# A change to a kernel

A Trainium2 kernel in raw Bass. Each change is traced through the code before it is run; then its result is given, and at the end why.

## The inputs

From the reference program:

~~~python
kernel_name = 'mk_conv_attn_hybrid_d2_conv_nchw256_r4_00a84d'
~~~

The reference program's inputs, by name, type and shape:

~~~text
x: float32 [4, 64, 16, 16]
L0_conv_Wg: float32 [32, 64]
L0_conv_bg: float32 [32]
L0_conv_Wt: float32 [32, 64]
L0_conv_bt: float32 [32]
L0_conv_Wp: float32 [32, 64]
L0_conv_bp: float32 [32]
L0_conv_Wo: float32 [64, 32]
L0_conv_bo: float32 [64]
L1_attn_W_attn: float32 [64, 192]
L1_attn_W_proj: float32 [64, 64]
L1_ffn_Wr: float32 [64, 8]
L1_ffn_br: float32 [8]
L1_ffn_W1: float32 [8, 64, 64]
L1_ffn_b1: float32 [8, 64]
L1_ffn_g1: float32 [8, 64]
L1_ffn_be1: float32 [8, 64]
L1_ffn_m1: float32 [8, 64]
L1_ffn_v1: float32 [8, 64]
L1_ffn_W2: float32 [8, 64, 64]
L1_ffn_b2: float32 [8, 64]
L1_ffn_g2: float32 [8, 64]
L1_ffn_be2: float32 [8, 64]
L1_ffn_m2: float32 [8, 64]
L1_ffn_v2: float32 [8, 64]
L1_ffn_Wo: float32 [8, 64, 64]
L1_ffn_bo: float32 [8, 64]
~~~

## The kernel

This version passes the check below. Parts that the changes do not touch are left out, as marked.

~~~python
from contextlib import ExitStack
import numpy as np
import concourse.bass as bass
from concourse import mybir
F32 = mybir.dt.float32
F32R = mybir.dt.float32r
BF16 = mybir.dt.bfloat16
ALU = mybir.AluOpType
ACT = mybir.ActivationFunctionType
X = mybir.AxisListType.X
P = 128
MASKED = -3.0e38
EPS_LN = 1e-5
EPS_BN = 1e-3
SHAPES = dict(B=4, C=64, CI=32, E=8)
ROWS = {"conv": SHAPES["C"] + 1}
ROLE_THETA, ROLE_PHI, ROLE_Q, ROLE_K = range(4)
PACKS = {
    "conv": (("th4", 256), ("vx", 129), ("g", 65), ("woT", 64)),
    "ident": (("ident", 128), ("roles", 4), ("experts", 8)),
    "attn": (("qk", 256), ("v", 64), ("proj", 64), ("causal", 128), ("bn", 40)),
    "ffn": (("w1", 512), ("w2", 512), ("wo", 256), ("wr", 8), ("br", 8), ("bo", 128)),
}
def columns(pack):
    at, start = {}, 0
    for name, n in PACKS[pack]:
        at[name] = slice(start, start + n)
        start += n
    return at, start
def laid_out(inputs):
    w = {n: np.asarray(inputs[n]) for n in inputs}
    C, CI, E = SHAPES["C"], SHAPES["CI"], SHAPES["E"]
# ... lines 33 to 37 left out
    B, N = w["x"].shape[0], w["x"].shape[2] * w["x"].shape[3]
# ... lines 39 to 45 left out
    e = np.arange(E)
    v["experts"][:] = p[:, None] % E == np.where(e // 2 % 2, e ^ 1, e)
    v = packs["conv"][1]
    for i, n in enumerate("tp"):
# ... lines 50 to 65 left out
    v["proj"][0:C, :] = w["L1_attn_W_proj"]
    v["causal"][:] = np.where(p[None, :] > p[:, None], MASKED, 0.0)
    for i in range(2):
        for j, n in enumerate(("g", "b", "m", "v", "be")):
# ... lines 70 to 88 left out
def conv_attention_moe(nc, a):
    B, C, H, W = a["out"].shape
    N = H * W
    CI, E = SHAPES["CI"], SHAPES["E"]
    NB = N // P
    HEADS, HS = 4, C // 4
    PAIRS = E * C // P
    assert (B, C, N, CI, NB, E, PAIRS) == (4, 64, 256, 32, 2, 8, 4)
    SB = 2
    HW = 2 * HS
    CX = 2 * C + 1
    with ExitStack() as ctx:
        def sb(name, shape, dt=F32):
            return ctx.enter_context(nc.sbuf_tensor(name, shape, dt))
        def ps(name, shape):
            return ctx.enter_context(nc.psum_tensor(name, shape, F32))
        def sem(name):
            return ctx.enter_context(nc.semaphore(name))
# ... lines 107 to 126 left out
        causal_bf = sb("causal_bf", [P, P], BF16)
        ones_r = sb("ones_r", [P, P], F32R)
        ones_f = sb("ones_f", [P, P])
        bn_var = sb("bn_var", [P, 2, PAIRS])
# ... lines 131 to 139 left out
        def per_batch(name, shape, dt=F32):
            return [sb(f"{name}{b}", shape, dt) for b in range(B)]
        def two(name, shape, dt=F32):
            return [sb(f"{name}{i}", shape, dt) for i in range(2)] * (B // 2)
        x1 = sb("x1", [C + 1, B, N])
        f_tmp = per_batch("f_tmp", [P, 2, N], F32R)
        th_s = per_batch("th_s", [P, N], F32R)
        ph_s = per_batch("ph_s", [P, N], F32R)
        vx = per_batch("vx", [P, NB, CX])
        m1 = per_batch("m1", [P, NB])
        diag1 = per_batch("diag1", [P, NB, P], F32R)
        p1 = per_batch("p1", [P, NB, N])
        r1 = per_batch("r1", [P, NB])
        t1 = per_batch("t1", [P, NB, C])
# ... lines 154 to 179 left out
        gwT = sb("gwT", [2 * E, N], F32R)
        cw = sb("cw", [P, N])
        h2 = sb("h2", [P, PAIRS, B * N])
        o_sb = sb("o_sb", [P, B // SB, N])
        A = ps("A", [P, 3, 512])
        PR = [ps(f"PR{i}", [P, 512]) for i in range(2)]
        Q = [ps(f"Q{i}", [P, 512]) for i in range(2)]
        M = ps("M", [P, 512])
        sums = [A[:, 2, 0:N], M[:, N:2 * N]]
        pv1 = [A[:, (b + 1) % 2, 0:NB * (C + 1)].rearrange("p (n c) -> p n c", n=NB) for b in range(B)]
        vps = Q[0][:, 0:NB * C]
        pv2 = M[:, N:2 * N]
        uT = M[:, 0:N]
        yTps = M[0:C, N:2 * N]
        x_in = [sem(f"x_in{i}") for i in range(2)]
        conv_in, ident_in, attn_in, ffn_in, out_done = map(
            sem, ("conv_in", "ident_in", "attn_in", "ffn_in", "out_done"))
        warm_ok = sem("warm_ok")
        filled = sem("filled")
        v_const = sem("v_const")
        vx_w, vxw_ok = sem("vx_w"), sem("vxw_ok")
        bn_step, bn_pow, wr_ok, sel_ok = map(sem, ("bn_step", "bn_pow", "wr_ok", "sel_ok"))
        f_ps, vx_ps, f_rnd, f_split, vx_ok = map(sem, ("f_ps", "vx_ps", "f_rnd", "f_split", "vx_ok"))
        s1_ps, m1_ok, d1_ok, s1t_ps, p1_ok, pv1_ps, r1_ok, t1_ok = map(
            sem, ("s1_ps", "m1_ok", "d1_ok", "s1t_ps", "p1_ok", "pv1_ps", "r1_ok", "t1_ok"))
        for i, l in enumerate(ln):
            for n in ("stats", "aggr", "eps", "pow", "xs", "T", "TT"):
                l["s_" + n] = sem(f"ln{i}_s_{n}")
        q_ps, k_ps, v_ps, q_rnd, k_rnd, k_split, q_ok, k_ok, v_ok = map(
            sem, ("q_ps", "k_ps", "v_ps", "q_rnd", "k_rnd", "k_split", "q_ok", "k_ok", "v_ok"))
        s2a_ps, s2b_ps, m2_ok, d2a_ok, d2b_ok, s2t_ps, p2_ok = map(
            sem, ("s2a_ps", "s2b_ps", "m2_ok", "d2a_ok", "d2b_ok", "s2t_ps", "p2_ok"))
        pv2_ps, u_ok, uT_ps, r2_ok, y2_ok, yT_ps, y_ok, pj_ps, t2_ok = map(
            sem, ("pv2_ps", "u_ok", "uT_ps", "r2_ok", "y2_ok", "yT_ps", "y_ok", "pj_ps", "t2_ok"))
        rows_done = sem("rows_done")
        layer_ps, relu_ok = ([sem(f"{name}{s}") for s in range(3)] for name in ("layer_ps", "relu_ok"))
        aff_ok = [sem(f"aff_ok{s}") for s in range(2)]
        xsum_ok = sem("xsum_ok")
        g_ps, g_step, g_exp, g_ok, gT_ps, gT_ok, wb_ps, cw_ps, cw_ok = map(
            sem, ("g_ps", "g_step", "g_exp", "g_ok", "gT_ps", "gT_ok", "wb_ps", "cw_ps", "cw_ok"))
        gated, l3_ps, o_ok = map(sem, ("gated", "l3_ps", "o_ok"))
        FILL = {"loads": 10, 1: 1, 2: 1}
        CONV_STEPS = 4
        KEYS_ON_PE = 1
        ATTN_SLOT = {4: 4, 5: 5, 5.1: 5, 5.2: 5, 5.3: 5, 5.5: 6, 5.6: 6, 6: 7, 6.1: 7, 6.2: 7, 7: 8, 7.1: 8, 8: 9, 8.1: 9, 8.15: 9, 9.9: 10, 8.2: 9,
                     8.25: 9, 9: 10, 9.1: 10, 10: 11, 10.2: 11}
        FFN_SLOT = {11.0: 13, 11.1: 13, 11.2: 14, 11.3: 15, 12.0: 16, 12.1: 16, 12.2: 16, 12.3: 16, 13.0: 16}
        FFN_PIECES = {11.0: (0, 0, 0), 11.1: (0, 0, 1), 11.2: (0, 0, 2), 11.3: (0, 0, 3),
                      12.0: (0, 1, 0), 12.1: (0, 1, 1), 12.2: (0, 1, 2), 12.3: (0, 1, 3), 13.0: (1, 0, 0)}
        SLOTS = 1 + ATTN_SLOT[10] + 2 * (B - 1)
        def slot_of(step, b):
            if step in FFN_SLOT:
                return FFN_SLOT[step] if b == 0 else None
            if step in (0.9, 1):
                return b + 1 if (b < 2) == (step == 1) else None
            if step in (10, 10.2) and (b == 2) != (step == 10.2):
                return None
            if step in (8.15, 8.25, 9.9) and b < B - 1:
                return None
            if step < CONV_STEPS:
                return int(step) + b
            return ATTN_SLOT[step] + 2 * b
        def schedule(*order):
            for slot in range(SLOTS):
                for step in order:
                    for b in range(B):
                        if slot_of(step, b) == slot:
                            yield step, b
        def diagonal(engine, out, m):
            n = m.shape[1]
            return engine.tensor_tensor(out, neg_ident[:, :].unsqueeze(1).to_broadcast([P, n, P]),
                                        m.unsqueeze(2).to_broadcast([P, n, P]), ALU.mult)
        def own_columns(v2_b, start):
            return v2_b[:, :, :, start:start + HS]
        SETS = [(0, 1), (2,), (3,)]
        SCORE_BANKS = [A[:, i, :] for i in range(2)]
        LAYER_BANKS = {(0, 0): (PR, PR), (0, 1): (SCORE_BANKS, PR), (1, 0): (SCORE_BANKS, PR), (1, 1): (SCORE_BANKS, PR),
                       (2, 0): (Q, PR), (2, 1): (Q, PR)}
        AFFINE = {0: (1, 3), 1: (0, 1), 2: ()}
        def order_of(s, i, q):
            return 2 * PAIRS // 2 * (q // 2) + 2 * i + q % 2 if s == 2 else PAIRS * i + q
        def layer(s, i, q):
            return order_of(s, i, q), LAYER_BANKS[s, i][q // 2][q % 2][:, 0:len(SETS[s]) * N]
        def finished(s, i, q):
            if i and q in AFFINE[s]:
                return aff_ok[s], AFFINE[s].index(q) + 1
            if s == 2:
                return relu_ok[s], order_of(s, i, q) + 1
            return relu_ok[s], PAIRS * i + len([p for p in range(q + 1) if not (i and p in AFFINE[s])])
        def columns_of(s):
            return slice(SETS[s][0] * N, (SETS[s][-1] + 1) * N)
        block = ctx.enter_context(nc.Block())
        @block.sync
        def _(sp):
            sp.dma_start(x1[:, 0, :], a["x1"][:, 0, :]).then_inc(x_in[0], 16)
            sp.dma_start(x1[:, 1:B, :], a["x1"][:, 1:B, :]).then_inc(x_in[1], 16)
            sp.dma_start(packs["attn"][:, :], a["pack_attn"]).then_inc(attn_in, 16)
            sp.dma_start(packs["ffn"][:, :], a["pack_ffn"]).then_inc(ffn_in, 16)
            ov = a["out"].rearrange("(s t) c h w -> s (t c) (h w)", t=SB)
            for s in range(B // SB):
                sp.wait_ge(o_ok, s + 1)
                sp.dma_start(ov[s], o_sb[:, s, :]).then_inc(out_done, 16)
            sp.wait_ge(out_done, 16 * (B // SB))
        @block.gpsimd
        def _(pool):
            pool.memset(ones_f[:, :], 1.0).then_inc(filled, 1)
            pool.memset(half[:, :], -0.5).then_inc(filled, 1)
            for i in range(2):
                pool.memset(own_columns(v2[i], HS), 1.0).then_inc(filled, 1)
            def root(i, b):
                pool.wait_ge(ln[i]["s_eps"], b + 1)
                pool.tensor_tensor(ln[i]["rs"][b][:, :], ln[i]["var"][b][:, :], half[:, 0:NB],
                                   ALU.pow).then_inc(ln[i]["s_pow"], 1)
            for step, b in schedule(9, 6, 10, 10.2, 7, 3, 0.9, 1):
                if step in (0.9, 1):
                    if b == 0:
                        pool.wait_ge(v_const, 2)
                        pool.wait_ge(filled, 2)
                    pool.wait_ge(m1_ok, b + 1)
                    diagonal(pool, diag1[b][:, :, :], m1[b][:, :]).then_inc(d1_ok, 1)
                if step == 3:
                    root(0, b)
                if step == 7 and b == 0:
                    pool.wait_ge(bn_step, 1)
# ... lines 304 to 313 left out
                if step in (10, 10.2) and 0 < b < B - 1:
                    pool.wait_ge(ln[1]["s_TT"], b + 1)
                    if b > 1:
                        pool.wait_ge(xsum_ok, b - 1)
                    first = (x2T[:, 0, :] if b == 1 else xsum[b - 2][:, :])
                    pool.tensor_tensor(xsum[b - 1][:, :], first, x2T[:, b, :],
                                       ALU.add).then_inc(xsum_ok, 1)
        @block.scalar
        def _(act):
            act.dma_start(packs["conv"][:, :], a["pack_conv"]).then_inc(conv_in, 16)
            act.dma_start(packs["ident"][:, :], a["pack_ident"]).then_inc(ident_in, 16)
            def copy(out, in_):
                return act.activation(out, in_, ACT.Copy)
            act.wait_ge(vx_w, 1)
            copy(conv_vx[:, 0:C], Q[1][0:C + 1, 0:C]).then_inc(vxw_ok, 1)
            def relu(s, i, q):
                n, bank = layer(s, i, q)
                out = (h2 if i else h1)[:, q, columns_of(s)]
                act.wait_ge(layer_ps[s], n + 1)
                act.activation(out, bank, ACT.Relu, bias=bn_c[:, i, q:q + 1],
                               scale=bn_s[:, i, q:q + 1]).then_inc(relu_ok[s], 1)
            def xT_copy(i, b, out, bank):
                act.wait_ge(ln[i]["s_T"], b + 1)
                copy(out, bank[:, 0:N]).then_inc(ln[i]["s_TT"], 1)
            for step, b in schedule(8, 10.2, 11.3, 0, 0.1, 2, 5.1, 5.2, 10, 8.2, 5, 11.0, 11.1, 5.6, 7, 11.2, 12.0, 12.2, 4):
                if step == 0:
                    act.wait_ge(f_ps, b + 1)
                    copy(f_tmp[b][:, :, :], Q[b % 2][:, :].rearrange("p (t n) -> p t n", t=2)).then_inc(f_rnd, 1)
                if step == 0.1:
                    act.wait_ge(vx_ps, b + 1)
                    copy(vx[b][:, :, :], PR[0][:, 0:NB * CX].rearrange("p (n c) -> p n c", n=NB)).then_inc(vx_ok, 1)
                if step == 2:
                    act.wait_ge(s1t_ps, b + 1)
                    act.activation(p1[b][:, :, :], Q[(b + 1) % 2][:, :].rearrange("p (n i) -> p n i", n=NB),
                                   ACT.Exp).then_inc(p1_ok, 1)
                if step == 4:
                    xT_copy(0, b, xT[b][:, :], Q[1] if b else PR[1])
                if step == 5:
                    act.wait_ge(v_ps, b + 1)
                    act.wait_ge(filled, 3 + b % 2)
                    if b > 1:
                        act.wait_ge(pv2_ps, b - 1)
                    copy(own_columns(v2[b], 0), vps.rearrange("p (n h d) -> p n h d", n=NB, h=HEADS)).then_inc(v_ok, 1)
                if step == 5.1:
                    if b > 1:
                        act.wait_ge(q_ok, b - 1)
                    act.wait_ge(q_ps, b + 1)
                    copy(qk_tmp[b][:, 0, :], PR[0][:, :]).then_inc(q_rnd, 1)
                if step == 5.2:
                    if b > 1:
                        act.wait_ge(k_ok, b - 1)
                    act.wait_ge(k_ps, b + 1)
                    copy(qk_tmp[b][:, 1, :], PR[1][:, :]).then_inc(k_rnd, 1)
                if step == 5.6 and b < KEYS_ON_PE:
                    act.wait_ge(k_split, b + 1)
                    copy(k_s[b][:, :, :].rearrange("p g n -> p (g n)"), PR[1][:, :]).then_inc(k_ok, 1)
                if step == 7:
                    if b > 1:
# ... lines 372 to 409 left out
        def _(v):
            def mul_add(out, in0, scalar, in1):
                return v.scalar_tensor_tensor(out=out, in0=in0, scalar=scalar, in1=in1, op0=ALU.mult, op1=ALU.add)
            v.memset(warm[:, :], 0.0).then_inc(warm_ok, 1)
            v.memset(ones_r[:, :].bitcast(F32), 1.0).then_inc(v_const, 1)
            v.wait_ge(ident_in, 16)
            v.tensor_scalar(neg_ident[:, :], ident, -1.0, None, ALU.mult).then_inc(v_const, 1)
            v.tensor_copy(ident_bf[:, :], ident).then_inc(v_const, 1)
            v.tensor_scalar(minus_hi[:, :], ident, role[ROLE_K], None, ALU.mult).then_inc(v_const, 1)
            def mask_constant():
                v.wait_ge(attn_in, 16)
                v.tensor_copy(causal_bf[:, :], packs["attn.causal"]).then_inc(v_const, 1)
            def norm_parameters(part):
                g, bb, m, var, be = (bn[:, :, j, :] for j in range(5))
                if part == 0:
                    v.wait_ge(attn_in, 16)
                    v.tensor_scalar(bn_var[:, :, :], var, EPS_BN, None, ALU.add).then_inc(bn_step, 1)
                    v.tensor_tensor(bn_d[:, :, :], bb, m, ALU.subtract).then_inc(bn_step, 1)
                    return
                v.wait_ge(bn_pow, 1)
                v.tensor_tensor(bn_s[:, :, :], g, bn_rs[:, :, :], ALU.mult).then_inc(bn_step, 1)
# ... lines 431 to 434 left out
            def expert_weights():
                v.wait_ge(ffn_in, 16)
                v.tensor_copy(pair_sel[:, :, :], packs["ident.experts"][0:2 * E, :].unsqueeze(2).to_broadcast([2 * E, E, C]))\
                    .then_inc(sel_ok, 1)
                v.tensor_scalar(wr4[:, :], wr, 1.0 / B, None, ALU.mult).then_inc(wr_ok, 1)
            def layer_norm(i, b, t, ready):
                l = ln[i]
                v.wait_ge(ready, b + 1)
                for n in range(NB):
                    v.bn_stats(l["st"][b][:, n, :], t[:, n, :]).then_inc(l["s_stats"], 1)
                for n in range(NB):
                    v.wait_ge(l["s_stats"], NB * b + n + 1)
                    v.bn_aggr(l["mv"][b][:, n, :], l["st"][b][:, n, :]).then_inc(l["s_aggr"], 1)
                v.wait_ge(l["s_aggr"], NB * (b + 1))
                v.tensor_scalar(l["var"][b][:, :], l["mv"][b][:, :, 1], EPS_LN, None, ALU.add).then_inc(l["s_eps"], 1)
            def affine(s, i, q):
                n, bank = layer(s, i, q)
                v.wait_ge(layer_ps[s], n + 1)
                v.wait_ge(bn_step, 5)
                v.tensor_scalar(h2[:, q, columns_of(s)], bank, bn_s[:, i, q:q + 1], bn_c[:, i, q:q + 1], ALU.mult,
                                ALU.add).then_inc(aff_ok[s], 1)
            def normed(i, b, t):
                l = ln[i]
                v.wait_ge(l["s_pow"], b + 1)
                for n in range(NB):
                    v.tensor_scalar(l["xs"][b][:, n, :, :], t[:, n, :].unsqueeze(1).to_broadcast([P, 2, C]),
                                    l["mv"][b][:, n, 0:1], l["rs"][b][:, n:n + 1],
                                    ALU.subtract, ALU.mult).then_inc(l["s_xs"], 1)
            for step, b in schedule(6, 8.1, 6.1, 6.2, 0.9, 1, 3, 0, 5.1, 5.3, 3.1, 9, 12.1, 9.1, 12.3, 8, 7, 2):
                if step == 0:
                    v.wait_ge(f_rnd, b + 1)
                    for i, (out, r) in enumerate(((th_s, ROLE_THETA), (ph_s, ROLE_PHI))):
                        mul_add(out[b][:, :], f_tmp[b][:, i, :].bitcast(F32), role[r],
                                Q[b % 2][:, i * N:(i + 1) * N]).then_inc(f_split, 1)
                if step in (0.9, 1):
                    v.wait_ge(s1_ps, b + 1)
                    v.tensor_reduce(m1[b][:, :], A[:, b % 2, :].rearrange("p (n j) -> p n j", n=NB), X,
                                    ALU.max).then_inc(m1_ok, 1)
                if step == 2 and b == 0:
                    mask_constant()
                    norm_parameters(0)
                if step == 3:
                    v.wait_ge(pv1_ps, b + 1)
                    v.reciprocal(r1[b][:, :], pv1[b][:, :, C]).then_inc(r1_ok, 1)
                    v.wait_ge(r1_ok, b + 1)
                    v.wait_ge(vx_ok, b + 1)
                    for n in range(NB):
                        i = mul_add(t1[b][:, n, :], pv1[b][:, n, 0:C], r1[b][:, n:n + 1], vx[b][:, n, C + 1:CX])
                    i.then_inc(t1_ok, 1)
                    layer_norm(0, b, t1[b], t1_ok)
                if step == 3.1:
                    normed(0, b, t1[b])
                if step == 7 and b == 0:
                    expert_weights()
                if step == 8 and b == 0:
                    norm_parameters(1)
                if step == 5.1:
                    v.wait_ge(q_rnd, b + 1)
                    mul_add(q_s[b][:, :, :].rearrange("p g n -> p (g n)"), qk_tmp[b][:, 0, :].bitcast(F32),
                            role[ROLE_Q], PR[0][:, :]).then_inc(q_ok, 1)
                if step == 5.3 and b >= KEYS_ON_PE:
                    v.wait_ge(k_rnd, b + 1)
                    mul_add(k_s[b][:, :, :].rearrange("p g n -> p (g n)"), qk_tmp[b][:, 1, :].bitcast(F32),
                            role[ROLE_K], PR[1][:, :]).then_inc(k_ok, 1)
                if step == 6:
                    v.wait_ge(s2a_ps, b + 1)
# ... lines 501 to 550 left out
            for s in range(B // SB):
                for q in range(PAIRS):
# ... lines 553 to 557 left out
                    if q in AFFINE[s]:
                        v.scalar_tensor_tensor(out=h, in0=h, scalar=0.0, in1=gate, op0=ALU.max, op1=ALU.mult)\
                            .then_inc(gated, 1)
                    else:
                        v.tensor_tensor(h, h, gate, ALU.mult).then_inc(gated, 1)
            v.wait_ge(cw_ok, 1)
# ... lines 564 to 567 left out
        def _(pe):
            def mm(out, lhsT, rhs, start=True, stop=True, **k):
                return pe.matmul(out, lhsT, rhs, start=start, stop=stop, **k)
            def keep_busy(step, bank):
                for _ in range(FILL[step]):
                    mm(bank, warm[:, 0:P], warm[:, 0:bank.shape[-1]])
            pe.wait_ge(warm_ok, 1)
            keep_busy("loads", M[:, :])
            pe.wait_ge(conv_in, 16)
            mm(Q[1][0:C + 1, 0:C], conv_g, conv_woT).then_inc(vx_w, 1)
            logits = [M[:, n * E:(n + 1) * E] for n in range(NB)]
            def transposed(i, b, bank):
                pe.wait_ge(ln[i]["s_xs"], NB * (b + 1))
                for n in range(NB):
                    last = pe.transpose(bank[:, n * P:(n + 1) * P],
                                        ln[i]["xs"][b][:, n, :, :].rearrange("p t c -> p (t c)"), ident)
                last.then_inc(ln[i]["s_T"], 1)
            def residual(*batches):
                pe.wait_ge(t2_ok, batches[-1] + 1)
                for n in range(NB):
                    for b in batches:
                        side = (b % SB) * C
                        mm(sums[b // SB][side:side + C, n * P:(n + 1) * P], t2[b][:, n, :], ident, start=(n == 0),
                           stop=False)
            def first_layer(s, q):
                n, bank = layer(s, 0, q)
                if s == 0 and q > 1:
                    pe.wait_ge(*finished(0, 0, q - 2))
                elif s == 1:
                    pe.wait_ge(*finished(0, 1, q))
                elif s == 2 and q > 1:
                    pe.wait_ge(*finished(1, 1, q))
                copy = slice((q % 2) * C, (q % 2) * C + C)
                mm(bank, w1[copy, q * P:(q + 1) * P],
                   x2T[copy, :, :].rearrange("p b n -> p (b n)")[:, columns_of(s)]).then_inc(layer_ps[s], 1)
            def second_layer(s, q):
                pe.wait_ge(*finished(s, 0, q + 1))
                if s == 0 and q == 0:
                    pe.wait_ge(p2_ok, 2 * B)
                for pair in (q, q + 1):
                    bank = layer(s, 1, pair)[1]
                    for e in range(2):
                        rows = slice(e * C, e * C + C)
                        to = ((e + pair) % 2) * C
                        last = mm(bank[to:to + C, :], w2[rows, pair, to:to + C], h1[rows, pair, columns_of(s)])
                    last.then_inc(layer_ps[s], 1)
            for step, b in schedule(8, 10.2, 6, 8.1, 8.15, 0.9, 3, 0, 0.1, 1, 2, 2.1, 5.1, 5, 10, 8.2, 8.25, 11.0, 7, 7.1, 5.5, 9,
                                    11.2, 12.0, 12.2, 9.9, 4):
                if step == 0:
                    pe.wait_ge(x_in[min(b, 1)], 16)
                    if b == 1:
                        pe.wait_ge(vxw_ok, 1)
                    if b > 1:
                        pe.wait_ge(f_split, 2 * (b - 1))
                    if b > 2:
                        pe.wait_ge(p1_ok, b - 2)
                    for i in range(2):
                        last = mm(Q[b % 2][:, i * N:(i + 1) * N], conv_th4[:, i, :], x1[:, b, :])
                    last.then_inc(f_ps, 1)
                if step == 0.1:
                    if b == 0:
                        pe.wait_ge(vxw_ok, 1)
                    else:
                        pe.wait_ge(vx_ok, b)
                    for n in range(NB):
                        for t in range(2):
                            last = mm(PR[0][t * C:(t + 1) * C, n * CX:(n + 1) * CX],
                                      x1[:, b, n * P + t * C:n * P + (t + 1) * C], conv_vx)
                    last.then_inc(vx_ps, 1)
                if step in (0.9, 1):
                    if b > 1:
                        pe.wait_ge(m1_ok, b - 1)
                    if b > 2:
                        pe.wait_ge(t1_ok, b - 2)
                    if b == 0:
                        keep_busy(1, A[:, b % 2, :])
                    pe.wait_ge(f_split, 2 * (b + 1))
                    for n in range(NB):
                        last = mm(A[:, b % 2, n * N:(n + 1) * N], th_s[b][:, n * P:(n + 1) * P], ph_s[b][:, :])
                    last.then_inc(s1_ps, 1)
                if step == 2:
                    pe.wait_ge(f_split, 2 * min(b + 2, B))
                    if b == 0:
                        keep_busy(2, Q[(b + 1) % 2][:, :])
                    if b > 1:
                        pe.wait_ge(p1_ok, b - 1)
                    for n in range(NB):
                        mm(Q[(b + 1) % 2][:, n * N:(n + 1) * N], ph_s[b][:, n * P:(n + 1) * P], th_s[b][:, :],
                           start=(n == 0), stop=False)
                if step == 2.1:
                    pe.wait_ge(d1_ok, b + 1)
                    for n in range(NB):
                        last = mm(Q[(b + 1) % 2][:, n * N:(n + 1) * N], ones_r[:, :],
                                  diag1[b][:, :, :].rearrange("p n i -> p (n i)"), start=False, stop=(n == NB - 1))
                    last.then_inc(s1t_ps, 1)
                if step == 3:
                    pe.wait_ge(m1_ok, min(b + 2, B))
                    if b > 2:
                        pe.wait_ge(t1_ok, b - 1)
                    pe.wait_ge(p1_ok, b + 1)
                    pe.wait_ge(vx_ok, b + 1)
                    for i in range(NB):
                        for j in range(NB):
                            for t in range(2):
                                tokens = slice(i * P + t * C, i * P + (t + 1) * C)
                                last = mm(pv1[b][t * C:(t + 1) * C, i, :], p1[b][:, j, tokens], vx[b][:, j, 0:C + 1],
                                          start=(j == 0), stop=(j == NB - 1))
                    last.then_inc(pv1_ps, 1)
                if step == 4:
                    if b == 0:
                        pe.wait_ge(ident_in, 16)
                    else:
                        pe.wait_ge(p1_ok, B - 1)
                        pe.wait_ge(ln[0]["s_TT"], b)
                    transposed(0, b, Q[1] if b else PR[1])
                if step == 5:
                    pe.wait_ge(p1_ok, B)
                    if b > 2:
                        pe.wait_ge(t2_ok, b - 2)
                    for n in range(NB):
                        for t in range(2):
                            last = mm(vps[t * C:(t + 1) * C, n * C:(n + 1) * C],
                                      xT[b][0:C, n * P + t * C:n * P + (t + 1) * C], attn_v)
                    last.then_inc(v_ps, 1)
                if step == 5.1:
                    if b == 0:
                        pe.wait_ge(attn_in, 16)
                        pe.wait_ge(vx_ok, B)
                    else:
                        pe.wait_ge(q_ok, b)
                        pe.wait_ge(k_ok, b)
                    pe.wait_ge(ln[0]["s_TT"], b + 1)
                    for g in range(2):
                        for i in range(2):
                            copy = slice(i * C, i * C + C)
                            last = mm(PR[i][:, g * N:(g + 1) * N], attn_qk[copy, g * P:(g + 1) * P], xT[b][copy, :],
                                      start=(g == 0), stop=(g == 1))
                            if g == 1:
                                last.then_inc((q_ps, k_ps)[i], 1)
                if step == 5.5 and b < KEYS_ON_PE:
                    if b == 0:
                        pe.wait_ge(v_const, 5)
                    pe.wait_ge(k_rnd, b + 1)
                    mm(PR[1][:, :], minus_hi[:, :], qk_tmp[b][:, 1, :], start=False, skip_group_check=True)\
                        .then_inc(k_split, 1)
                def rows(s, h, cols):
                    return s[b][64 * (h % 2):64 * (h % 2) + 64, h // 2, cols]
                def scores(bank, t, g, left, right, left_cols, right_cols, start):
                    return mm(bank[:, g, :], rows(left, 2 * g + t, left_cols), rows(right, 2 * g + t, right_cols),
                              start=start, stop=False)
                def mask(out, left, right, heads, stop):
                    return mm(out, left[:, :], right[:, :].unsqueeze(1).to_broadcast([P, heads, P]), start=False,
                              stop=stop)
                first, second, both = slice(0, P), slice(P, N), slice(0, N)
                if step == 6:
                    if b > 0:
                        pe.wait_ge(p2_ok, 2 * b)
                    else:
                        pe.wait_ge(v_const, 5)
                        pe.wait_ge(t1_ok, B)
                    pe.wait_ge(q_ok, b + 1)
                    pe.wait_ge(k_ok, b + 1)
                    mixed = A[:, 0, :].rearrange("p (g t j) -> p t g j", g=2, t=2)
                    wide = [A[:, 1 + t, :].rearrange("p (g j) -> p g j", g=2) for t in range(2)]
                    scores(mixed[:, 0, :, :], 0, 0, q_s, k_s, first, first, True)
                    scores(wide[1], 1, 0, q_s, k_s, second, both, True)
                    scores(mixed[:, 0, :, :], 0, 1, q_s, k_s, first, first, False).then_inc(rows_done, 1)
                    scores(wide[1], 1, 1, q_s, k_s, second, both, False)
                    scores(wide[0], 0, 0, q_s, k_s, second, both, True)
# ... lines 737 to 760 left out
                if step == 7.1:
                    pe.wait_ge(d2a_ok, b + 1)
                    pe.wait_ge(d2b_ok, b + 1)
                    by_head = diag2[b][:, :, :, :].rearrange("p (g t) n i -> p t g (n i)", t=2)
                    for t in range(2):
                        last = mm(A[:, t, :].rearrange("p (g i) -> p g i", g=2), ones_r[:, :], by_head[:, t, :, :],
                                  start=False)
                        if t == 0:
                            last.then_inc(s2t_ps, 1)
                    mm(A[:, 2, :].rearrange("p (h i) -> p h i", h=HEADS), ones_r[:, :], diag2[b][:, :, 1, :],
                       start=False).then_inc(s2t_ps, 1)
                if step == 8:
                    pe.wait_ge(v_ok, b + 1)
                    if b > 0:
                        pe.wait_ge(y_ok, b)
                    for k, order in ((0, (0, 2, 1, 3)), (1, (0, 1, 2, 3))):
                        for h in order:
                            bank = 2 if k else h % 2
                            if h < 2:
                                pe.wait_ge(p2_ok, 2 * b + 1 + min(bank, 1))
                            weights = p2[b][:, 2, h * P:(h + 1) * P] if k else \
                                p2[b][:, bank, (h // 2) * N:(h // 2 + 1) * N]
                            last = mm(pv2[HW * h:HW * (h + 1), (second if k else both)], v2[b][:, k, h, :], weights,
                                      start=(k == 0), stop=(k == 1))
                    last.then_inc(pv2_ps, 1)
# ... lines 786 to 796 left out
                if step == 9:
                    pe.wait_ge(v_ok, min(b + 3, B))
                    if b > 0:
                        pe.wait_ge(t2_ok, b)
                    pe.wait_ge(y_ok, b + 1)
                    for n in range(NB):
                        for t in range(2):
                            last = mm(Q[0][t * C:(t + 1) * C, n * C:(n + 1) * C],
                                      yT[b][:, n * P + t * C:n * P + (t + 1) * C], attn_proj)
                    last.then_inc(pj_ps, 1)
                if step in (8.15, 8.25):
                    residual(int(step == 8.25))
                if step == 9.9:
                    pe.wait_ge(xsum_ok, B - 2)
                    pe.wait_ge(wr_ok, 1)
                    pe.wait_ge(y_ok, B)
                    for n in range(NB):
                        mm(logits[n], xsum[B - 3][0:C, n * P:(n + 1) * P], wr4[0:C, :], start=(n == 0), stop=False)
                        mm(logits[n], ones_f[0:1, :], br, start=False, stop=False)
                if step in (10, 10.2):
                    pe.wait_ge(p1_ok, B)
                    pe.wait_ge(ln[0]["s_TT"], B)
                    if b > 0:
# ... lines 820 to 823 left out
                if step in FFN_PIECES:
                    s, i, q = FFN_PIECES[step]
                    if i == 0:
# ... lines 827 to 831 left out
                        first_layer(s, q + 1)
                    else:
                        second_layer(s, q)
            def third_layer(s, q):
                pe.wait_ge(gated, PAIRS * s + q + 1)
                for t in range(SB):
                    b = SB * s + t
                    last = mm(sums[s][t * C:t * C + C, :], wo[:, q, :], h2[:, q, b * N:(b + 1) * N], start=False,
                              stop=(q == PAIRS - 1))
                if q == PAIRS - 1:
                    last.then_inc(l3_ps, 1)
# ... lines 843 to 864 left out
            for q in range(PAIRS):
                last = mm(A[:, q // 2, (q % 2) * N:(q % 2 + 1) * N],
                          pair_sel[:, 2 * q:2 * q + 2, :].rearrange("e t c -> e (t c)"), gwT[:, :])
                if q % 2:
                    last.then_inc(wb_ps, 1)
            mm(M[:, 0:N], bo, gwT[:, :].bitcast(F32)).then_inc(cw_ps, 1)
            second_layer(2, 0)
            first_layer(2, 2)
# ... lines 873 to 882 left out
def kernel(**inputs):
# ... lines 884 to 888 left out
    for name, v in laid_out(inputs).items():
        arrays[f"in_{name}_dram"] = v
        args[name] = nc.dram_tensor(f"in_{name}_dram", v.shape, _mybir.dt.from_np(v.dtype), kind="ExternalInput").ap()
    args["out"] = nc.dram_tensor("out_0_dram", inputs["x"].shape, _mybir.dt.float32, kind="ExternalOutput").ap()
# ... lines 893 to 896 left out
~~~

## The check

Each version is built for the chip and then run in the instruction-level simulator with its race detector on. The run must end, and the outputs must be finite and agree with the reference within bounds. A version can fail by a data race, a semaphore race, a deadlock, NaN or inf, wrong values, a read of memory that it has not written, or a refusal by the build. The simulator fills memory that was never written with NaN and refuses most reads of bytes that still belong to an earlier tile.

## Change 1, to the kernel above

~~~diff
--- before.py
+++ after.py
@@ -1,4 +1,5 @@
 from contextlib import ExitStack
+import itertools
 import numpy as np
 import concourse.bass as bass
 from concourse import mybir
@@ -186,7 +187,8 @@
         Q = [ps(f"Q{i}", [P, 512]) for i in range(2)]
         M = ps("M", [P, 512])
         sums = [A[:, 2, 0:N], M[:, N:2 * N]]
-        pv1 = [A[:, (b + 1) % 2, 0:NB * (C + 1)].rearrange("p (n c) -> p n c", n=NB) for b in range(B)]
+        pv1 = [bank[:, 0:NB * (C + 1)].rearrange("p (n c) -> p n c", n=NB) for bank in (PR[1], M, Q[1], M)]
+        s1t = [(A[:, 2, :], Q[0])[b % 2] for b in range(B)]
         vps = Q[0][:, 0:NB * C]
         pv2 = M[:, N:2 * N]
         uT = M[:, 0:N]
@@ -218,29 +220,28 @@
         g_ps, g_step, g_exp, g_ok, gT_ps, gT_ok, wb_ps, cw_ps, cw_ok = map(
             sem, ("g_ps", "g_step", "g_exp", "g_ok", "gT_ps", "gT_ok", "wb_ps", "cw_ps", "cw_ok"))
         gated, l3_ps, o_ok = map(sem, ("gated", "l3_ps", "o_ok"))
-        FILL = {"loads": 10, 1: 1, 2: 1}
-        CONV_STEPS = 4
+        FILL = {"loads": 10, 1: 1}
+        BATCH_OF = {2.8: 3, 3: 3, 3.05: 3, 3.1: 2, 3.15: 3}
         KEYS_ON_PE = 1
         ATTN_SLOT = {4: 4, 5: 5, 5.1: 5, 5.2: 5, 5.3: 5, 5.5: 6, 5.6: 6, 6: 7, 6.1: 7, 6.2: 7, 7: 8, 7.1: 8, 8: 9, 8.1: 9, 8.15: 9, 9.9: 10, 8.2: 9,
                      8.25: 9, 9: 10, 9.1: 10, 10: 11, 10.2: 11}
         FFN_SLOT = {11.0: 13, 11.1: 13, 11.2: 14, 11.3: 15, 12.0: 16, 12.1: 16, 12.2: 16, 12.3: 16, 13.0: 16}
         FFN_PIECES = {11.0: (0, 0, 0), 11.1: (0, 0, 1), 11.2: (0, 0, 2), 11.3: (0, 0, 3),
                       12.0: (0, 1, 0), 12.1: (0, 1, 1), 12.2: (0, 1, 2), 12.3: (0, 1, 3), 13.0: (1, 0, 0)}
+        FRONT_SLOTS = 7
         SLOTS = 1 + ATTN_SLOT[10] + 2 * (B - 1)
         def slot_of(step, b):
             if step in FFN_SLOT:
                 return FFN_SLOT[step] if b == 0 else None
-            if step in (0.9, 1):
-                return b + 1 if (b < 2) == (step == 1) else None
+            if step in BATCH_OF:
+                return FRONT_SLOTS if b == BATCH_OF[step] else None
             if step in (10, 10.2) and (b == 2) != (step == 10.2):
                 return None
             if step in (8.15, 8.25, 9.9) and b < B - 1:
                 return None
-            if step < CONV_STEPS:
-                return int(step) + b
             return ATTN_SLOT[step] + 2 * b
         def schedule(*order):
-            for slot in range(SLOTS):
+            for slot in range(FRONT_SLOTS, SLOTS):
                 for step in order:
                     for b in range(B):
                         if slot_of(step, b) == slot:
@@ -290,8 +291,9 @@
                 pool.wait_ge(ln[i]["s_eps"], b + 1)
                 pool.tensor_tensor(ln[i]["rs"][b][:, :], ln[i]["var"][b][:, :], half[:, 0:NB],
                                    ALU.pow).then_inc(ln[i]["s_pow"], 1)
-            for step, b in schedule(9, 6, 10, 10.2, 7, 3, 0.9, 1):
-                if step in (0.9, 1):
+            front = ((1, 0), (1, 1), (1, 2), (3, 0), (1, 3), (3, 1), (3, 2))
+            for step, b in itertools.chain(front, schedule(9, 6, 10, 10.2, 7, 3)):
+                if step == 1:
                     if b == 0:
                         pool.wait_ge(v_const, 2)
                         pool.wait_ge(filled, 2)
@@ -335,7 +337,9 @@
             def xT_copy(i, b, out, bank):
                 act.wait_ge(ln[i]["s_T"], b + 1)
                 copy(out, bank[:, 0:N]).then_inc(ln[i]["s_TT"], 1)
-            for step, b in schedule(8, 10.2, 11.3, 0, 0.1, 2, 5.1, 5.2, 10, 8.2, 5, 11.0, 11.1, 5.6, 7, 11.2, 12.0, 12.2, 4):
+            front = ((0, 0), (0.1, 0), (0, 1), (0.1, 1), (0, 2), (0.1, 2), (2, 0), (0, 3), (0.1, 3), (2, 1), (2, 2), (4, 0),
+                     (2, 3), (5.1, 0), (5.2, 0), (4, 1), (5.6, 0), (5, 0))
+            for step, b in itertools.chain(front, schedule(8, 10.2, 11.3, 5.1, 5.2, 10, 8.2, 5, 11.0, 11.1, 7, 11.2, 12.0, 12.2, 4)):
                 if step == 0:
                     act.wait_ge(f_ps, b + 1)
                     copy(f_tmp[b][:, :, :], Q[b % 2][:, :].rearrange("p (t n) -> p t n", t=2)).then_inc(f_rnd, 1)
@@ -344,7 +348,7 @@
                     copy(vx[b][:, :, :], PR[0][:, 0:NB * CX].rearrange("p (n c) -> p n c", n=NB)).then_inc(vx_ok, 1)
                 if step == 2:
                     act.wait_ge(s1t_ps, b + 1)
-                    act.activation(p1[b][:, :, :], Q[(b + 1) % 2][:, :].rearrange("p (n i) -> p n i", n=NB),
+                    act.activation(p1[b][:, :, :], s1t[b].rearrange("p (n i) -> p n i", n=NB),
                                    ACT.Exp).then_inc(p1_ok, 1)
                 if step == 4:
                     xT_copy(0, b, xT[b][:, :], Q[1] if b else PR[1])
@@ -460,13 +464,16 @@
                     v.tensor_scalar(l["xs"][b][:, n, :, :], t[:, n, :].unsqueeze(1).to_broadcast([P, 2, C]),
                                     l["mv"][b][:, n, 0:1], l["rs"][b][:, n:n + 1],
                                     ALU.subtract, ALU.mult).then_inc(l["s_xs"], 1)
-            for step, b in schedule(6, 8.1, 6.1, 6.2, 0.9, 1, 3, 0, 5.1, 5.3, 3.1, 9, 12.1, 9.1, 12.3, 8, 7, 2):
+            front = ((0, 0), (1, 0), (0, 1), (0, 2), (1, 1), (1, 2), (2, 0), (0, 3), (3, 0), (3.05, 0), (1, 3), (3.1, 0),
+                     (3, 1), (3.05, 1), (3, 2), (3.1, 1), (5.1, 0), (3, 3), (3.05, 2))
+            for step, b in itertools.chain(front, schedule(6, 8.1, 6.1, 6.2, 3.1, 5.1, 5.3, 3.05, 3.15, 9, 12.1, 9.1, 12.3, 8,
+                                                           7)):
                 if step == 0:
                     v.wait_ge(f_rnd, b + 1)
                     for i, (out, r) in enumerate(((th_s, ROLE_THETA), (ph_s, ROLE_PHI))):
                         mul_add(out[b][:, :], f_tmp[b][:, i, :].bitcast(F32), role[r],
                                 Q[b % 2][:, i * N:(i + 1) * N]).then_inc(f_split, 1)
-                if step in (0.9, 1):
+                if step == 1:
                     v.wait_ge(s1_ps, b + 1)
                     v.tensor_reduce(m1[b][:, :], A[:, b % 2, :].rearrange("p (n j) -> p n j", n=NB), X,
                                     ALU.max).then_inc(m1_ok, 1)
@@ -481,8 +488,9 @@
                     for n in range(NB):
                         i = mul_add(t1[b][:, n, :], pv1[b][:, n, 0:C], r1[b][:, n:n + 1], vx[b][:, n, C + 1:CX])
                     i.then_inc(t1_ok, 1)
+                if step == 3.05:
                     layer_norm(0, b, t1[b], t1_ok)
-                if step == 3.1:
+                if step in (3.1, 3.15):
                     normed(0, b, t1[b])
                 if step == 7 and b == 0:
                     expert_weights()
@@ -611,16 +619,17 @@
                         to = ((e + pair) % 2) * C
                         last = mm(bank[to:to + C, :], w2[rows, pair, to:to + C], h1[rows, pair, columns_of(s)])
                     last.then_inc(layer_ps[s], 1)
-            for step, b in schedule(8, 10.2, 6, 8.1, 8.15, 0.9, 3, 0, 0.1, 1, 2, 2.1, 5.1, 5, 10, 8.2, 8.25, 11.0, 7, 7.1, 5.5, 9,
-                                    11.2, 12.0, 12.2, 9.9, 4):
+            front = ((0, 0), (0.1, 0), (0, 1), (0.1, 1), (1, 0), (0, 2), (0.1, 2), (2, 0), (1, 1), (2.1, 0), (1, 2), (0, 3),
+                     (0.1, 3), (2, 1), (3, 0), (1, 3), (2.1, 1), (2, 2), (2.1, 2), (3, 1), (2, 3), (3, 2), (4, 0), (2.1, 3),
+                     (5.1, 0), (3, 3), (5, 0), (4, 1), (5.5, 0))
+            for step, b in itertools.chain(front, schedule(8, 10.2, 6, 8.1, 8.15, 5.1, 5, 10, 8.2, 8.25, 11.0, 7, 7.1, 9, 11.2,
+                                                           12.0, 12.2, 9.9, 4)):
                 if step == 0:
                     pe.wait_ge(x_in[min(b, 1)], 16)
                     if b == 1:
                         pe.wait_ge(vxw_ok, 1)
                     if b > 1:
                         pe.wait_ge(f_split, 2 * (b - 1))
-                    if b > 2:
-                        pe.wait_ge(p1_ok, b - 2)
                     for i in range(2):
                         last = mm(Q[b % 2][:, i * N:(i + 1) * N], conv_th4[:, i, :], x1[:, b, :])
                     last.then_inc(f_ps, 1)
@@ -634,11 +643,9 @@
                             last = mm(PR[0][t * C:(t + 1) * C, n * CX:(n + 1) * CX],
                                       x1[:, b, n * P + t * C:n * P + (t + 1) * C], conv_vx)
                     last.then_inc(vx_ps, 1)
-                if step in (0.9, 1):
+                if step == 1:
                     if b > 1:
                         pe.wait_ge(m1_ok, b - 1)
-                    if b > 2:
-                        pe.wait_ge(t1_ok, b - 2)
                     if b == 0:
                         keep_busy(1, A[:, b % 2, :])
                     pe.wait_ge(f_split, 2 * (b + 1))
@@ -646,24 +653,23 @@
                         last = mm(A[:, b % 2, n * N:(n + 1) * N], th_s[b][:, n * P:(n + 1) * P], ph_s[b][:, :])
                     last.then_inc(s1_ps, 1)
                 if step == 2:
-                    pe.wait_ge(f_split, 2 * min(b + 2, B))
-                    if b == 0:
-                        keep_busy(2, Q[(b + 1) % 2][:, :])
+                    pe.wait_ge(f_split, 2 * (3 if b == 1 else b + 1))
                     if b > 1:
                         pe.wait_ge(p1_ok, b - 1)
                     for n in range(NB):
-                        mm(Q[(b + 1) % 2][:, n * N:(n + 1) * N], ph_s[b][:, n * P:(n + 1) * P], th_s[b][:, :],
+                        mm(s1t[b][:, n * N:(n + 1) * N], ph_s[b][:, n * P:(n + 1) * P], th_s[b][:, :],
                            start=(n == 0), stop=False)
                 if step == 2.1:
                     pe.wait_ge(d1_ok, b + 1)
                     for n in range(NB):
-                        last = mm(Q[(b + 1) % 2][:, n * N:(n + 1) * N], ones_r[:, :],
+                        last = mm(s1t[b][:, n * N:(n + 1) * N], ones_r[:, :],
                                   diag1[b][:, :, :].rearrange("p n i -> p (n i)"), start=False, stop=(n == NB - 1))
                     last.then_inc(s1t_ps, 1)
                 if step == 3:
-                    pe.wait_ge(m1_ok, min(b + 2, B))
-                    if b > 2:
-                        pe.wait_ge(t1_ok, b - 1)
+                    if b == 2:
+                        pe.wait_ge(f_split, 2 * B)
+                    if b == 3:
+                        pe.wait_ge(t1_ok, 2)
                     pe.wait_ge(p1_ok, b + 1)
                     pe.wait_ge(vx_ok, b + 1)
                     for i in range(NB):
@@ -677,7 +683,7 @@
                     if b == 0:
                         pe.wait_ge(ident_in, 16)
                     else:
-                        pe.wait_ge(p1_ok, B - 1)
+                        pe.wait_ge(t1_ok, B - 1)
                         pe.wait_ge(ln[0]["s_TT"], b)
                     transposed(0, b, Q[1] if b else PR[1])
                 if step == 5:
@@ -724,7 +730,8 @@
                         pe.wait_ge(p2_ok, 2 * b)
                     else:
                         pe.wait_ge(v_const, 5)
-                        pe.wait_ge(t1_ok, B)
+                        pe.wait_ge(m1_ok, B)
+                        pe.wait_ge(p1_ok, B - 1)
                     pe.wait_ge(q_ok, b + 1)
                     pe.wait_ge(k_ok, b + 1)
                     mixed = A[:, 0, :].rearrange("p (g t j) -> p t g j", g=2, t=2)
@@ -770,6 +777,8 @@
                     mm(A[:, 2, :].rearrange("p (h i) -> p h i", h=HEADS), ones_r[:, :], diag2[b][:, :, 1, :],
                        start=False).then_inc(s2t_ps, 1)
                 if step == 8:
+                    if b == 0:
+                        pe.wait_ge(t1_ok, B)
                     pe.wait_ge(v_ok, b + 1)
                     if b > 0:
                         pe.wait_ge(y_ok, b)
~~~

### Trace

1. The hunks, in order.
- `import itertools` is added.
- `pv1` moves from A banks 0/1 to `(PR[1], M, Q[1], M)`. A new `s1t` puts even batches on `A[:, 2, :]` and odd ones on `Q[0]`.
- `FILL[2]` and `CONV_STEPS` go. `BATCH_OF` and `FRONT_SLOTS = 7` come in, and `schedule` now covers slots 7 to 17.
- Pool, ACT, Vector and PE each get a hand-written `front` list. The schedules drop steps 0 to 3 apart from a few batch-3 (and 3.1 batch-2) pieces.
- ACT's exp reads `s1t[b]`. Vector's step 3 is split into 3 and 3.05, and 3.15 joins 3.1.
- PE waits change: step 0 loses `p1_ok`, step 1 loses `t1_ok`, and steps 2, 3, 4, 6 and 8 get new ones.

2. Is every piece still issued once on each engine? Slots below 7 held 4 (b=0 slot 4, b=1 slot 6) and 5, 5.1, 5.2, 5.5, 5.6 for b=0.
- PE's front has (4,0), (5.1,0), (5,0), (4,1), (5.5,0).
- ACT's front has (4,0), (5.1,0), (5.2,0), (4,1), (5.6,0), (5,0).
- Vector's front has (5.1,0), (2,0) and all four of step 3. Slot 7 adds (3.1,2), (3.05,3), (3.15,3).
- Pool adds (3,3) in slot 7 through `BATCH_OF`.

The counts agree: `s_eps`, `s_pow`, `s_xs`, `m1_ok`, `d1_ok` and `p1_ok` still rise in batch order.

3. Can the fronts deadlock?
- PE (1,2) waits `f_split` 6. Vector (0,2) needs `f_rnd` 3, and ACT (0,2) follows PE (0,2), already issued.
- PE (2.1,2) waits `d1_ok` 3. Pool (1,2) precedes pool (3,0), so no cycle forms.
- PE (2.1,3) needs `d1_ok` 4. Pool (1,3) sits behind (3,0), whose `s_eps` 1 comes from Vector (3.05,0), after PE (3,0), issued earlier.
- PE (4,0) needs `s_xs` 2 from Vector (3.1,0), which sits before (3,1).
- ACT (4,0) sits before (2,3), and PE (4,0) before (2.1,3).
- PE (4,1) needs `t1_ok` 3 and `s_xs` 4. Vector (3,2) and (3.1,1) precede (5.1,0).
- ACT (5.6,0) needs `k_split` 1 from PE (5.5,0), PE's last front item, whose `v_const` 5 comes from Vector (2,0).

Every producer is issued before its waiter blocks it.

4. New bank uses, bank by bank.
- A2: `s1t[0]` is read by exp 0. PE (2,2) waits `pe.wait_ge(p1_ok, b - 1)`, value 1. Step 6 waits `p1_ok` 3 and `m1_ok` 4 before it takes A0 to A2.
- Q0: (2,1) waits `f_split` 6, so batch 2's readers are done. (2,3) waits `p1_ok` 2. (5,0) waits `p1_ok` 4.
- Q1: (0,3) waits `f_split` 4. (3,2) waits 8. (4,1) waits `t1_ok` 3.
- PR1: pv1 of batch 0 is read before `t1_ok` 1, which leads to `s_xs` 2, which (4,0) waits on. (5.1,0) waits `s_TT` 1.
- M: (3,3) waits `t1_ok` 2, and step 8 for b=0 waits `t1_ok` 4 before `pv2` is written.

The removed step 0 wait on `p1_ok` guarded Q1 as an s1t bank, a use that is gone. The removed step 1 wait on `t1_ok` guarded pv1 in A, also gone. All the moved buffers are covered.

5. Does `s1t[1].rearrange(...)` stand on a bare tensor `Q[0]`? Elsewhere the code slices first. Tensors are described as offering `rearrange`, so this alone gives no refusal.

6. ACT's order around batch 0 has changed too. Before, schedule order gave slot 5: 5.1, 5.2, 5; then slot 6: 5.6, 4 (b=1). So `copy(own_columns(v2[b], 0), vps...)` for b=0 came before ACT (5.6,0) and (4,1). Now the front ends `(4, 1), (5.6, 0), (5, 0)`: the copy from `vps = Q[0][:, 0:NB * C]` comes after both. Question: who relied on the old order?

7. PE step 5 for b=1 sits in slot 7, since 5+2=7. It writes the same `vps`, Q0 columns 0 to 127, all 128 partitions. Its own waits are `pe.wait_ge(p1_ok, B)` and, only for b>2, `pe.wait_ge(t2_ok, b - 2)`. Neither concerns ACT's v copy of batch 0.

Waits issued just before it on PE in slot 7:
- (6,0): `v_const` 5, `m1_ok` 4, `p1_ok` 3, `q_ok` 1, `k_ok` 1.
- (5.1,1): `q_ok` 1, `k_ok` 1, `s_TT` 2.

In the old order `k_ok` 1 was raised by ACT (5.6,0) and `s_TT` 2 by ACT (4,1), both after the batch-0 copy on ACT's strict FIFO. Observing either put the copy in the past.

In the new order `s_TT` 2 and `k_ok` 1 are raised before ACT issues the copy. `q_ok` 1 comes from Vector after `q_rnd` 1, earlier still. The copy's only signal is `v_ok` 1. PE first waits on it at (8,0), slot 9, or (9,0), slot 10, both later than (5,1).

8. Could something else close it? Vector and Pool are not shown waiting on `v_ok`. ACT's next item, (5.1,1), waits on `q_ps` 2, which PE raises just before (5,1), but nothing from it returns to PE in between. Lines 737 to 760, the tail of step 6 and start of step 7, are left out; the printed score and step 5 lines show no `v_ok` wait there.

So ACT's read of Q0 (v of batch 0) and PE's write of Q0 (v of batch 1) are unordered. The Trainium skill's PSUM page says that a TensorE write beside a ScalarE read on one bank and quadrant collides, the hardware does not arbitrate, and a semaphore must guard by bank. In time PE may be late, after the score and q/k matmuls, but lateness is not an order.

9. Do later batches share the fault? For (5,2) in slot 9, `s_TT` 3 comes from ACT (4,2), slot 8, after ACT (5,1) in slot 7. For (5,3) in slot 11, `s_TT` 4 from ACT (4,3), slot 10, follows ACT (5,2) in slot 9. Only the pair b=0/b=1 is open.

10. Weighing: deadlock, counts and moved banks trace clean. The single fault is the reordered ACT copy, which strips PE (5,1) of its implicit guard on Q0. The forecast is that the race detector reports PE's batch-1 v matmuls against ACT's batch-0 v copy. The remaining doubt is a hidden wait in the omitted step 6 lines.

Verdict before the run: it fails with a data race (chance of passing: 14 in 100).

### Result

The version failed with a data race.

~~~text
PsumBankConflict: PSUM bank conflict (core 0): PE WRITE(Q0) and the earlier Activation READ(Q0) both use PSUM bank 5, partitions 0-31, and nothing orders them: the earlier instruction is Activation instruction #21 and engine PE is only synchronized with Activation instructions through #20.
Prior Instruction I-152 : ACT Activation wait:S[filled]>=3 out=[dt.float32@v20_set:[[256, 128], [32, 8], [1, 16]]] in=[dt.float32@Q0_set:[[512, 128], [1, 128]], 0, 1, 0] func=ActivationFunctionType.Copy  update:S[v_ok]++1
Current Instruction I-747 :  PE Matmult wait:S[p1_ok]>=4 out=[dt.float32@Q0_set:[[512, 64], [1, 64]]] in=[dt.float32@pack_attn_set+256:[[552, 64], [1, 64]], dt.float32@xT1_set:[[256, 64], [1, 64]]] start_tensor_calc=True stop_tensor_calc=True tile_size=(64, 64) tile_position=(0, 0) 
~~~

## Trying a fix

Steps 6 to 8 found it: I-152 is ACT's (5,0) copy out of `vps`, raising `v_ok`; I-747 is PE's step 5 v matmul into Q0, carrying `p1_ok` 4. Bank 5 needs PE to wait for `v_ok` of the preceding batch, placed at its reuse in step 5.

~~~diff
--- before.py
+++ after.py
@@ -689,4 +689,6 @@
                 if step == 5:
                     pe.wait_ge(p1_ok, B)
+                    if b > 0:
+                        pe.wait_ge(v_ok, b)
                     if b > 2:
                         pe.wait_ge(t2_ok, b - 2)
~~~

For batch 1, `v_ok` 1 proves that ACT has finished reading Q0. ACT (5,0) needs only `v_ps` 1, `filled` 3 and front items whose producers PE has already issued, so no cycle forms. Batches 2 and 3 wait for copies of slots 7 and 9, also reachable; the former's `v_ps` 2 precedes the wait, the latter's `pv2_ps` 1 comes from PE (8,0). The remaining risk is another race that this one hid. Chance of passing: 88 in 100.

The patched version passed the check.

The run confirms that PE's wait on `v_ok` closes the reported race and that the simulator reports no further fault; the patched version was not run on a chip. The patch cures the fault. It keeps the change whole and gives up only PE's freedom to write batch 1 before ACT's read ends. For batches 2 and 3 step 5.1 already implies that order. By reading alone, moving `(5, 0)` before `(4, 1)` in ACT's front is another place to mend, since `s_TT` 2 would then cover the copy; that version was not run.

## Why change 1 failed

The deciding rule is the one in the message: two engines that use one PSUM bank on the same partitions need an order between them. Slot order used to supply it, because ACT, a strict FIFO, issued the batch-0 copy before the copies whose counts PE awaits in step 5.1.

The Trainium skill's PSUM page says the hardware does not arbitrate, so an overlap would raise `PSUM_COLLISION` or spoil data. On a chip it was not run.

The trace in hindsight. The forecast was right. Steps 6 and 7 decided it and hold: ACT's copy moved behind (4,1) and (5.6,0), and PE's (5,1) had no wait on `v_ok`.

Step 4 holds for the s1t and pv1 uses that it lists; its "All the moved buffers are covered" does not extend to the v copy, whose bank did not move.

Step 8 rested partly on left-out lines 737 to 760; the message settles that they hold no sufficient wait. The patched version changes only step 5's waits and passes, which settles steps 3 and 5 in the simulator: no deadlock, and `Q[0]` accepted as a bare tensor. It does not test step 9, because it adds the `v_ok` wait for batches 2 and 3 as well; that step rests on the printed slots and waits.

To carry over. When a hand-written issue list moves a PSUM access later on its engine, check each access that another engine makes afterwards to that bank on the same partitions: on an in-order engine, a wait on a neighbouring instruction's semaphore covers the moved access only while that access is issued before the neighbour.
